# A change to a kernel

A Trainium2 kernel in Tile for eight cores. Each change is traced through the code before it is run; then its result is given, and at the end why.

## The inputs

From the reference program:

~~~python
kernel_name = 'mk_flamingo_gated_d2_seqx_r4_02be8a'
~~~

The reference program's inputs, by name, type and shape, before any split over the cores:

~~~text
x: bfloat16 [4, 512, 256]
ctx_1024: bfloat16 [4, 64, 256]
g_xattn: bfloat16 [2]
g_ffn: bfloat16 [2]
L0_xattn_Wq: bfloat16 [256, 256]
L0_xattn_Wk: bfloat16 [256, 256]
L0_xattn_Wv: bfloat16 [256, 256]
L0_xattn_Wo: bfloat16 [256, 256]
L0_ffn_gate_w: bfloat16 [8, 256]
L0_ffn_W1: bfloat16 [8, 256, 1024]
L0_ffn_b1: bfloat16 [8, 1024]
L0_ffn_W2: bfloat16 [8, 1024, 256]
L0_ffn_b2: bfloat16 [8, 256]
L0_ffn_sW1: bfloat16 [256, 1024]
L0_ffn_sb1: bfloat16 [1024]
L0_ffn_sW2: bfloat16 [1024, 256]
L0_ffn_sb2: bfloat16 [256]
L1_xattn_Wq: bfloat16 [256, 256]
L1_xattn_bq: bfloat16 [256]
L1_xattn_Wk: bfloat16 [256, 256]
L1_xattn_bk: bfloat16 [256]
L1_xattn_Wv: bfloat16 [256, 256]
L1_xattn_bv: bfloat16 [256]
L1_xattn_ln_gamma: bfloat16 [256]
L1_xattn_ln_beta: bfloat16 [256]
L1_ffn_Wr: bfloat16 [256, 8]
L1_ffn_W1: bfloat16 [8, 256, 1024]
L1_ffn_b1: bfloat16 [8, 1024]
L1_ffn_W2: bfloat16 [8, 1024, 256]
L1_ffn_b2: bfloat16 [8, 256]
~~~

## The kernel

This version passes the check below.

~~~python
import concourse.bass as bass
import concourse.tile as tile
from concourse import mybir
from concourse.replica_groups import get_cc_xor_peer_info
F32 = mybir.dt.float32
BF = mybir.dt.bfloat16
U32 = mybir.dt.uint32
ALU = mybir.AluOpType
ACT = mybir.ActivationFunctionType
AX = mybir.AxisListType
I32 = mybir.dt.int32
PE, AC = mybir.EngineType.PE, mybir.EngineType.Activation
NE = 8
RING = 4
MINC = 48
EPS = 1e-5
WARM0 = 16
def input_shard_spec():
    return {
        "x": (("core_a", "core_b"), "hbm", None),
        "ctx_1024": (("core_a", "core_b"), None, None),
    }
def kernel(tc, ins, outs):
    nc = tc.nc
    out = outs[0]
    from contextlib import ExitStack
    with ExitStack() as st:
        cp = st.enter_context(tc.sbuf_pool(name="const", bufs=1))
        wk = st.enter_context(tc.sbuf_pool(name="work", bufs=2))
        hp = st.enter_context(tc.sbuf_pool(name="hid", bufs=3))
        ps = st.enter_context(tc.psum_pool(name="ps", bufs=1))
        def pst(shape, dt, tag, bufs):
            return ps.tile(shape, dt, name=tag, tag=tag, bufs=bufs)
        ones = cp.tile([128, 256], BF, name="ones")
        nc.vector.memset(ones[:], 1.0)
        def keep_warm(n, tag="Y", bufs=2):
            p = pst([128, 256], F32, tag, bufs)
            for _ in range(n):
                nc.tensor.matmul(p[:], lhsT=ones[:, 0:128], rhs=ones[:], start=True, stop=True)
        keep_warm(WARM0)
        ident = cp.tile([128, 128], BF, name="ident")
        nc.gpsimd.memset(ident[:], 0.0)
        nc.gpsimd.affine_select(out=ident[:], in_=ident[:], pattern=[[-1, 128]], compare_op=ALU.not_equal,
                                fill=1.0, base=0, channel_multiplier=1)
        gt = cp.tile([128, 4], BF, name="gt")
        nc.gpsimd.dma_start(out=gt[:, 0:2], in_=ins["g_xattn"][None, :].to_broadcast([128, 2]))
        x_bf = cp.tile([128, 2, 256], BF, name="x_bf")
        ctx_sb = cp.tile([64, 256], BF, name="ctx_sb")
        def loadw(nm, eng):
            t = cp.tile([128, 2, 256], BF, name=nm, tag="wnat", bufs=4)
            eng.dma_start(out=t[:], in_=ins[nm].rearrange("(k p) d -> p k d", p=128))
            return t
        wk0 = loadw("L0_xattn_Wk", nc.sync)
        nc.scalar.dma_start(out=ctx_sb[:], in_=ins["ctx_1024"].rearrange("b s d -> (b s) d"))
        nc.sync.dma_start(out=x_bf[:], in_=ins["x"].rearrange("b (i p) d -> p (b i) d", p=128))
        wv0 = loadw("L0_xattn_Wv", nc.scalar)
        wq0 = loadw("L0_xattn_Wq", nc.sync)
        wo0 = loadw("L0_xattn_Wo", nc.scalar)
        sW = cp.tile([128, 8, 512], BF, name="sW", tag="t8")
        sWf = sW[:].rearrange("p a b -> p (a b)")
        sW1 = sWf[:, 0:2048].rearrange("p (k f) -> p k f", k=2)
        sW2 = sWf[:, 2048:4096].rearrange("p (c d) -> p c d", c=8)
        nc.sync.dma_start(out=sW1, in_=ins["L0_ffn_sW1"].rearrange("(k p) f -> p k f", p=128))
        nc.sync.dma_start(out=sW2, in_=ins["L0_ffn_sW2"].rearrange("(c p) d -> p c d", p=128))
        rowsB = cp.tile([128, 128], BF, name="rowsB")
        nc.vector.memset(rowsB[:], 0.0)
        nc.scalar.dma_start(out=rowsB[10:18, :], in_=ins["L0_ffn_gate_w"][:, 0:128])
        nc.sync.dma_start(out=rowsB[18:26, :], in_=ins["L0_ffn_gate_w"][:, 128:256])
        nc.sync.dma_start(out=rowsB[0:8, :], in_=ins["L0_ffn_sb1"].rearrange("(c p) -> c p", p=128))
        b1 = [cp.tile([8, 1024], BF, name=f"b1_{l}") for l in range(2)]
        b2 = [cp.tile([9, 256], BF, name=f"b2_{l}") for l in range(2)]
        wall = {}
        def loadhalf(l, u, h):
            wall[l, u, h] = t = cp.tile([128, 4, 2048], BF, name=f"wall_{l}_{u}_{h}")
            src = ins[f"L{l}_ffn_W{u}"][4 * h:4 * h + 4]
            if u == 1:
                nc.sync.dma_start(out=t[:].rearrange("p e (k f) -> p (e k) f", k=2),
                                  in_=src.rearrange("e (k p) f -> p (e k) f", p=128))
            else:
                nc.sync.dma_start(out=t[:].rearrange("p e (c d) -> p (e c) d", c=8),
                                  in_=src.rearrange("e (c p) d -> p (e c) d", p=128))
        def load(t, src):
            nc.sync.dma_start(out=t, in_=src)
        bkb = cp.tile([64, 256], BF, name="bkb")
        bvb = cp.tile([64, 256], BF, name="bvb")
        gam = cp.tile([128, 256], BF, name="gam")
        bet = cp.tile([128, 256], BF, name="bet")
        wr = cp.tile([128, 2, 8], BF, name="wr")
        loadhalf(0, 1, 0)
        load(b1[0][:], ins["L0_ffn_b1"][:, :])
        wk1 = loadw("L1_xattn_Wk", nc.sync)
        wv1 = loadw("L1_xattn_Wv", nc.sync)
        load(bkb[:], ins["L1_xattn_bk"][None, :].to_broadcast([64, 256]))
        load(bvb[:], ins["L1_xattn_bv"][None, :].to_broadcast([64, 256]))
        wq1 = loadw("L1_xattn_Wq", nc.sync)
        loadhalf(0, 2, 0)
        load(b2[0][0:8, :], ins["L0_ffn_b2"][:, :])
        load(b2[0][8:9, :], ins["L0_ffn_sb2"][None, :])
        load(b1[1][:], ins["L1_ffn_b1"][:, :])
        load(gam[:], ins["L1_xattn_ln_gamma"][None, :].to_broadcast([128, 256]))
        load(bet[:], ins["L1_xattn_ln_beta"][None, :].to_broadcast([128, 256]))
        load(wr[:], ins["L1_ffn_Wr"].rearrange("(k p) e -> p k e", p=128))
        load(b2[1][0:8, :], ins["L1_ffn_b2"][:, :])
        loadhalf(0, 1, 1)
        loadhalf(0, 2, 1)
        for h in range(2):
            loadhalf(1, 1, h)
            loadhalf(1, 2, h)
        nc.gpsimd.dma_start(out=rowsB[8:10, :], in_=ins["L1_xattn_bq"].rearrange("(c p) -> c p", p=128))
        nc.gpsimd.dma_start(out=gt[:, 2:4], in_=ins["g_ffn"][None, :].to_broadcast([128, 2]))
        iota8 = cp.tile([128, 8], F32, name="iota8")
        nc.gpsimd.iota(iota8[:], pattern=[[1, 8]], base=0, channel_multiplier=0, allow_small_or_imprecise_dtypes=True)
        iotaP = cp.tile([128, 1], F32, name="iotaP")
        nc.gpsimd.iota(iotaP[:], pattern=[[0, 1]], base=0, channel_multiplier=1, allow_small_or_imprecise_dtypes=True)
        mhalf = cp.tile([128, 2], F32, name="mhalf")
        nc.gpsimd.memset(mhalf[:], -0.5)
        bm16 = cp.tile([128, 8, 16], F32, name="bm16")
        nc.gpsimd.memset(bm16[:], 1.0)
        nc.gpsimd.affine_select(out=bm16[:], in_=bm16[:], pattern=[[-16, 8], [0, 16]], compare_op=ALU.is_ge,
                                fill=0.0, base=0, channel_multiplier=1)
        nc.gpsimd.affine_select(out=bm16[:], in_=bm16[:], pattern=[[16, 8], [0, 16]], compare_op=ALU.is_ge,
                                fill=0.0, base=15, channel_multiplier=-1)
        iota1 = cp.tile([128, 256], BF, name="iota1")
        nc.gpsimd.iota(iota1[:], pattern=[[1, 256]], base=1, channel_multiplier=0, allow_small_or_imprecise_dtypes=True)
        upper = cp.tile([128, 128], BF, name="upper")
        nc.gpsimd.memset(upper[:], 1.0)
        nc.gpsimd.affine_select(out=upper[:], in_=upper[:], pattern=[[1, 128]], compare_op=ALU.is_gt,
                                fill=0.0, base=0, channel_multiplier=-1)
        DV = mybir.EngineType.DVE
        ordered = tc.manual_schedule(engines={PE, AC, DV})
        ordered.__enter__()
        warm = cp.tile([128, 1], F32, name="warm")
        nc.scalar.activation(warm[:], ones[:, 0:1], ACT.Gelu)
        tg = cp.tile([128, 4], F32, name="tg")
        tgh = cp.tile([128, 1], F32, name="tgh")
        def copy(eng, dst, src):
            (nc.vector.tensor_copy if eng == "v" else nc.scalar.copy)(dst, src)
        def transp(dst, src_list, eng, rows=128):
            n = len(src_list)
            p = pst([128, n, 128], BF, "tp", 2)
            for i, s in enumerate(src_list):
                nc.tensor.transpose(p[:, i, 0:rows], s, ident[0:rows, 0:rows])
            copy(eng, dst, p[:, :, 0:rows])
        def rstd(mv, nm):
            rs = cp.tile([128, 2], F32, name=f"rs_{nm}")
            ve = wk.tile([128, 2], F32, name="ve", tag="ve")
            nc.vector.tensor_scalar(ve[:], mv[:, :, 1], EPS, None, op0=ALU.add)
            nc.gpsimd.tensor_tensor(rs[:], ve[:], mhalf[:], op=ALU.pow)
            return rs
        def ln_stats(srcs, nm):
            mv = wk.tile([128, 2, 2], F32, name="mv", tag="mv")
            st6 = wk.tile([128, 2, 6], F32, name="bst", tag="bst")
            for i in range(2):
                nc.vector.bn_stats(st6[:, i, :], srcs[i])
            for i in range(2):
                nc.vector.bn_aggr(mv[:, i, :], st6[:, i, :])
            return mv, rstd(mv, nm)
        ctxT = cp.tile([128, 2, 64], BF, name="ctxT")
        transp(ctxT[:], [ctx_sb[:, 0:128], ctx_sb[:, 128:256]], "v", rows=64)
        def wT(w, e0, e1):
            t = cp.tile([128, 2, 256], BF, name="wT", tag="wT", bufs=3)
            for k in range(2):
                transp(t[:, k, :].rearrange("p (j o) -> p j o", j=2),
                       [w[:, j, 128 * k:128 * k + 128] for j in range(2)], e0 if k == 0 else e1)
            return t
        at16 = cp.tile([128, 8192], BF, name="at16", tag="t16")
        def proj(wt, tag):
            p = pst([128, 2, 64], F32, tag, 2)
            for j in range(2):
                for k in range(2):
                    nc.tensor.matmul(p[:, j, :], lhsT=wt[:, k, 128 * j:128 * j + 128], rhs=ctxT[:, k, :],
                                     start=(k == 0), stop=(k == 1))
            return p
        kbd, vbd = (at16[:, o:o + 1024].rearrange("p (j h s) -> p j h s", j=2, h=8) for o in (0, 1024))
        KW = at16[:, 2048:4096].rearrange("p (k j f) -> p k j f", k=2, j=2)
        VW = at16[:, 4096:6144].rearrange("p (q d) -> p q d", q=8)
        wk0T = wT(wk0, "v", "s")
        pk = proj(wk0T, "Y")
        mv, rs = ln_stats([x_bf[:, i, :] for i in range(2)], "a0")
        for j in range(2):
            nc.vector.tensor_tensor(kbd[:, j], pk[:, j, None, :].to_broadcast([128, 8, 64]),
                                    bm16[:, :, 0:1].to_broadcast([128, 8, 64]), op=ALU.mult)
        wv0T = wT(wv0, "s", "s")
        pv = proj(wv0T, "Y")
        vT = cp.tile([128, 2, 64], F32, name="vT")
        nc.scalar.copy(vT[:], pv[:])
        for j in range(2):
            nc.gpsimd.tensor_tensor(vbd[:, j], vT[:, j, None, :].to_broadcast([128, 8, 64]),
                                    bm16[:, :, 0:1].to_broadcast([128, 8, 64]), op=ALU.mult)
        xnk = cp.tile([128, 2, 256], BF, name="xn", tag="xn", bufs=2)
        xnT = cp.tile([128, 2, 256], BF, name="xnT", tag="xnT", bufs=2)
        for i in range(2):
            nc.vector.tensor_scalar(xnk[:, i, :], x_bf[:, i, :], mv[:, i, 0:1], rs[:, i:i + 1],
                                    op0=ALU.subtract, op1=ALU.mult)
        def make_KW(j):
            for k in range(2):
                p = pst([128, 512], F32, "A", 3)
                nc.tensor.matmul(p[:], lhsT=wq0[:, j, 128 * k:128 * k + 128], rhs=kbd[:, j].rearrange("p h s -> p (h s)"),
                                 start=True, stop=True)
                copy("v" if k == 0 else "s", KW[:, k, j, :], p[:])
        make_KW(0)
        for i in range(2):
            transp(xnT[:, :, 128 * i:128 * i + 128], [xnk[:, i, 0:128], xnk[:, i, 128:256]], "v" if i == 0 else "s")
        make_KW(1)
        wo0T = wT(wo0, "v", "v")
        nc.scalar.activation(tg[:, 0:2], gt[:, 0:2], ACT.Tanh)
        vsum = cp.tile([128, 2], F32, name="vsum")
        nc.vector.tensor_reduce(vsum[:], vT[:], axis=AX.X, op=ALU.add)
        vsb = cp.tile([128, 2, 128], BF, name="vsb")
        nc.vector.tensor_copy(vsb[:], vsum[:, :, None].to_broadcast([128, 2, 128]))
        nc.vector.tensor_scalar(tgh[:], tg[:, 0:1], 0.5, None, op0=ALU.mult)
        sgT = cp.tile([128, 8, 256], BF, name="sgT", tag="h4")
        def scores(q):
            p = pst([128, 2, 256], F32, "A", 3)
            for u in range(2):
                pr = 2 * q + u
                j, hh = pr // 4, pr % 4
                for k in range(2):
                    nc.tensor.matmul(p[:, u, :], lhsT=KW[:, k, j, 128 * hh:128 * hh + 128], rhs=xnT[:, k, :],
                                     start=(k == 0), stop=(k == 1))
            nc.scalar.activation(sgT[:, 2 * q:2 * q + 2, :], p[:], ACT.Tanh, scale=0.125)
        def values(q):
            p = pst([128, 2, 256], F32, "Y", 2)
            for u in range(2):
                pr = 2 * q + u
                j, hh = pr // 4, pr % 4
                nc.tensor.matmul(p[:, u, :], lhsT=vbd[:, j].rearrange("p h s -> p (h s)")[:, 128 * hh:128 * hh + 128],
                                 rhs=wo0T[:, j, :], start=True, stop=True)
            nc.vector.tensor_scalar(VW[:, 2 * q:2 * q + 2, :], p[:], tgh[:], None, op0=ALU.mult)
        x1 = cp.tile([128, 2, 256], F32, name="x1", tag="xres", bufs=2)
        ao2 = pst([128, 2, 256], F32, "acc", 1)
        ao = [ao2[:, i, :] for i in range(2)]
        def attend(q):
            for pr in (2 * q, 2 * q + 1):
                for i in range(2):
                    nc.tensor.matmul(ao[i], lhsT=sgT[:, pr, 128 * i:128 * i + 128], rhs=VW[:, pr, :],
                                     start=(pr == 0 and i == 0), stop=(pr == 7 and i == 1))
        scores(0)
        scores(1)
        values(0)
        scores(2)
        values(1)
        scores(3)
        values(2)
        attend(0)
        values(3)
        cB = pst([128, 256], F32, "tp", 2)
        for j in range(2):
            nc.tensor.matmul(cB[:], lhsT=vsb[:, j, :], rhs=wo0T[:, j, :], start=(j == 0), stop=(j == 1))
        xc = cp.tile([128, 2, 256], F32, name="xc", tag="xres", bufs=2)
        for i in range(2):
            nc.vector.scalar_tensor_tensor(xc[:, i, :], cB[:], tgh[:], x_bf[:, i, :], op0=ALU.mult, op1=ALU.add)
        attend(1)
        bTs = cp.tile([128, 128], F32, name="bTs")
        gateT = cp.tile([128, 2, 8], BF, name="gateT")
        transp(bTs[:, None, :], [rowsB[:]], "s")
        nc.gpsimd.tensor_copy(gateT[:], bTs[:, 10:26].rearrange("p (k e) -> p k e", k=2))
        bqT = cp.tile([128, 2], BF, name="bqT")
        nc.gpsimd.tensor_copy(bqT[:], bTs[:, 8:10])
        nc.scalar.activation(tg[:, 2:4], gt[:, 2:4], ACT.Tanh)
        attend(2)
        attend(3)
        def x_make0(i):
            nc.vector.tensor_tensor(x1[:, i, :], xc[:, i, :], ao[i], op=ALU.add)
        M1 = cp.tile([128, 2, 256], BF, name="M1")
        bqB = cp.tile([128, 256], F32, name="bqB")
        gamt = cp.tile([128, 256], F32, name="gamt")
        x1b = cp.tile([128, 2, 256], F32, name="x1b")
        late = []
        def l1_context():
            wts = []
            for nm, w in (("wk1T", wk1), ("wv1T", wv1)):
                t = cp.tile([128, 2, 256], BF, name="wT", tag="wT", bufs=3)
                for k in range(2):
                    transp(t[:, k, :].rearrange("p (j o) -> p j o", j=2),
                           [w[:, j, 128 * k:128 * k + 128] for j in range(2)], "s" if nm == "wk1T" else "v")
                    yield
                wts.append(t)
            kv1 = []
            for nm, wt, bb in (("k1", wts[0], bkb), ("v1", wts[1], bvb)):
                p = pst([64, 256], F32, "tp", 2)
                for k in range(2):
                    nc.tensor.matmul(p[:], lhsT=ctxT[:, k, :], rhs=wt[:, k, :], start=(k == 0), stop=(k == 1))
                t = cp.tile([64, 256], BF, name=nm)
                nc.vector.tensor_tensor(t[:], p[:], bb[:], op=ALU.add)
                kv1.append(t)
                yield
            yield
            kvp = pst([128, 2, 128], F32, "tp", 2)
            for j in range(2):
                nc.tensor.matmul(kvp[:, j, :], lhsT=kv1[0][:, 128 * j:128 * j + 128], rhs=kv1[1][:, 128 * j:128 * j + 128],
                                 start=True, stop=True)
            kvbd = cp.tile([128, 2, 128], BF, name="kvbd")
            for j in range(2):
                nc.vector.scalar_tensor_tensor(kvbd[:, j, :], kvp[:, j, :], 0.25, bm16[:].rearrange("p a b -> p (a b)"),
                                               op0=ALU.mult, op1=ALU.mult)
            yield
            yield
            for k in range(2):
                mp = pst([128, 256], F32, "tp", 2)
                for j in range(2):
                    nc.tensor.matmul(mp[:, 128 * j:128 * j + 128], lhsT=wq1[:, j, 128 * k:128 * k + 128],
                                     rhs=kvbd[:, j, :], start=True, stop=True)
                nc.vector.tensor_copy(M1[:, k, :], mp[:])
                nc.vector.tensor_tensor(M1[:, k, 128 * k:128 * k + 128], mp[:, 128 * k:128 * k + 128], ident[:], op=ALU.add)
                yield
            yield
            cs = pst([128, 256], F32, "tp", 2)
            for k in range(2):
                nc.tensor.matmul(cs[:], lhsT=ones[:, 0:128], rhs=M1[:, k, :], start=(k == 0), stop=(k == 1))
            for k in range(2):
                nc.vector.scalar_tensor_tensor(M1[:, k, :], cs[:], -1.0 / 256, M1[:, k, :], op0=ALU.mult, op1=ALU.add)
            yield
            bqp = pst([128, 2, 128], F32, "tp", 2)
            for j in range(2):
                nc.tensor.matmul(bqp[:, j, :], lhsT=bqT[:, j:j + 1].to_broadcast([128, 128]), rhs=kvbd[:, j, :],
                                 start=True, stop=True)
            nc.vector.tensor_copy(bqB[:], bqp[:].rearrange("p a b -> p (a b)"))
            nc.gpsimd.tensor_scalar(gamt[:], gam[:], tg[:, 1:2], None, op0=ALU.mult)
            bett = cp.tile([128, 256], F32, name="bett", tag="wnat", bufs=4)
            nc.gpsimd.tensor_scalar(bett[:], bet[:], tg[:, 1:2], None, op0=ALU.mult)
            for i in range(2):
                nc.gpsimd.tensor_tensor(x1b[:, i, :], x1[:, i, :], bett[:], op=ALU.add)
            yield
            every = cp.tile([128, 8, 512], BF, name="every", tag="t8")
            nc.gpsimd.memset(every[:].bitcast(F32), 0.0)
            late.append(every)
            yield
        hS = cp.tile([128, 8, 256], BF, name="hS", tag="h4")
        def moe(l, x_in, lag, x_make=None, extra=iter(())):
            def adv(g, n=1):
                for _ in range(n):
                    next(g, None)
            xn = cp.tile([128, 2, 256], BF, name="xn", tag="xn", bufs=2)
            xT = cp.tile([128, 2, 256], BF, name="xnT", tag="xnT", bufs=2)
            mv = wk.tile([128, 2, 2], F32, name="mv", tag="mv")
            for i in range(2):
                if x_make is not None:
                    x_make(i)
                st6 = wk.tile([128, 6], F32, name="bst", tag="bst")
                nc.vector.bn_stats(st6[:], x_in[:, i, :])
                nc.vector.bn_aggr(mv[:, i, :], st6[:])
                nc.vector.tensor_scalar(xn[:, i, :], x_in[:, i, :], mv[:, i, 0:1], None, op0=ALU.subtract)
                transp(xT[:, :, 128 * i:128 * i + 128], [xn[:, i, 0:128], xn[:, i, 128:256]], "s")
                if i == 0 and l == 0:
                    adv(extra, 2)
                    keep_warm(4)
                elif i == 0:
                    keep_warm(6)
            rs = rstd(mv, f"f{l}")
            if l == 1:
                keep_warm(4)
            rw = gateT if l == 0 else wr
            nb = 9 if l == 0 else 8
            def ct(shape, nm, dt=F32):
                return cp.tile(shape, dt, name=f"{nm}{l}")
            hAll = cp.tile([128, RING, 8, 256], BF, name="hAll", tag="t16")
            acc2 = pst([128, 2, 256], F32, "acc", 1)
            acc = [acc2[:, i, :] for i in range(2)]
            def shared():
                xs = cp.tile([128, 2, 256], BF, name="xs", tag="xnT", bufs=2)
                for i in range(2):
                    dg = wk.tile([128, 128], BF, name="dg", tag="dg")
                    nc.scalar.activation(dg[:], ident[:], ACT.Copy, scale=rs[:, i:i + 1])
                    p = pst([128, 2, 128], F32, "A", 3)
                    for k in range(2):
                        nc.tensor.matmul(p[:, k, :], lhsT=xn[:, i, 128 * k:128 * k + 128], rhs=dg[:], start=True, stop=True)
                    nc.scalar.copy(xs[:, :, 128 * i:128 * i + 128], p[:])
                    yield
                for c2 in range(4):
                    p = pst([128, 2, 256], F32, "A", 3)
                    for u in range(2):
                        c = 2 * c2 + u
                        for k in range(2):
                            nc.tensor.matmul(p[:, u, :], lhsT=sW1[:, k, 128 * c:128 * c + 128], rhs=xs[:, k, :],
                                             start=(k == 0), stop=(k == 1))
                    for u in range(2):
                        c = 2 * c2 + u
                        nc.scalar.activation(hS[:, c, :], p[:, u, :], ACT.Gelu, bias=bTs[:, c:c + 1])
                    yield
                for c in range(8):
                    for i in range(2):
                        nc.tensor.matmul(acc[i], lhsT=hS[:, c, 128 * i:128 * i + 128], rhs=sW2[:, c, :],
                                         start=(c == 0 and i == 0), stop=False)
                    yield
            gs = shared() if l == 0 else iter(())
            lp = pst([128, 2, 8], F32, "tp", 2)
            for i in range(2):
                for k in range(2):
                    nc.tensor.matmul(lp[:, i, :], lhsT=xT[:, k, 128 * i:128 * i + 128], rhs=rw[:, k, :],
                                     start=(k == 0), stop=(k == 1))
            adv(gs)
            keep_warm(0 if l == 0 else 8)
            mx = ct([128, 2, 8], "mx")
            mi = ct([128, 2, 8], "mi", U32)
            for i in range(2):
                nc.vector.max(mx[:, i, :], lp[:, i, :])
            for i in range(2):
                nc.vector.max_index(mi[:, i, :], mx[:, i, :], lp[:, i, :])
            m = ct([128, 2, 2, 8], "m", BF)
            nc.vector.tensor_tensor(m[:], iota8[:, None, None, :].to_broadcast([128, 2, 2, 8]),
                                    mi[:, :, 0:2, None].to_broadcast([128, 2, 2, 8]), op=ALU.is_equal)
            msum = ct([128, 2, 8], "msum", BF)
            nc.vector.tensor_tensor(msum[:], m[:, :, 0, :], m[:, :, 1, :], op=ALU.add)
            pp = pst([128, 3, 8], F32, "tp", 2)
            nc.tensor.matmul(pp[:, 2, :], lhsT=ones[:, 0:128], rhs=msum[:, 0, :], start=True, stop=False)
            nc.tensor.matmul(pp[:, 2, :], lhsT=ones[:, 0:128], rhs=msum[:, 1, :], start=False, stop=True)
            nc.tensor.matmul(pp[:, 0, :], lhsT=upper[:], rhs=msum[:, 0, :], start=True, stop=True)
            nc.tensor.matmul(pp[:, 1, :], lhsT=upper[:], rhs=msum[:, 1, :], start=True, stop=False)
            nc.tensor.matmul(pp[:, 1, :], lhsT=ones[:, 0:128], rhs=msum[:, 0, :], start=False, stop=True)
            adv(gs)
            bb = ct([128, 8, 8], "bb")
            bbp = pst([128, 8, 8], F32, "Y", 2)
            for c in range(8):
                nc.tensor.matmul(bbp[:, c, :], lhsT=b1[l][:, 128 * c:128 * c + 128], rhs=ident[0:8, 0:8], start=True, stop=True)
            copy("v" if l == 0 else "s", bb[:], bbp[:])
            dd = ct([128, 2, 1], "dd")
            nc.gpsimd.tensor_tensor(dd[:], mx[:, :, 0:1], mx[:, :, 1:2], op=ALU.subtract)
            nc.gpsimd.tensor_tensor(dd[:, :, 0], dd[:, :, 0], rs[:], op=ALU.mult)
            th = ct([128, 2, 1], "th")
            nc.scalar.activation(th[:], dd[:], ACT.Tanh, scale=0.5)
            ww = ct([128, 2, 2], "ww")
            nc.gpsimd.tensor_scalar(ww[:, :, 0:1], th[:], 0.5, 0.5, op0=ALU.mult, op1=ALU.add)
            nc.gpsimd.tensor_scalar(ww[:, :, 1:2], th[:], -0.5, 0.5, op0=ALU.mult, op1=ALU.add)
            pos1 = ct([128, 2, 8], "pos1")
            nc.vector.scalar_tensor_tensor(pos1[:], pp[:, 0:2, :], 1.0, msum[:], op0=ALU.add, op1=ALU.mult)
            cnt = ct([128, 8], "cnt")
            cols = ct([128, 8], "cols", I32)
            nc.vector.tensor_scalar(cols[:], pp[:, 2, :], float(MINC), None, op0=ALU.max)
            cols1 = ct([128, 8], "cols1", I32)
            nc.vector.tensor_scalar(cols1[:], pp[:, 2, :], 1.0, None, op0=ALU.max)
            off9 = ct([128, 9], "off9")
            nc.gpsimd.memset(off9[:, 0:1], 0.0)
            offi = ct([128, 8], "offi", I32)
            comb = cp.tile([128, 2, 9], BF, name=f"comb{l}")
            nc.gpsimd.memset(comb[:], 1.0)
            mw = ct([128, 2, 2, 8], "mw")
            nc.gpsimd.tensor_tensor(mw[:], m[:], ww[:, :, :, None].to_broadcast([128, 2, 2, 8]), op=ALU.mult)
            nc.gpsimd.tensor_tensor(comb[:, :, 0:8], mw[:, :, 0, :], mw[:, :, 1, :], op=ALU.add)
            adv(gs)
            ys = [pst([128, 2, 256], F32, "Y", 2) for _ in range(2)]
            for h in range(4):
                nc.tensor.matmul(ys[h // 2][:, h % 2, :], lhsT=ones[:, 0:128], rhs=ones[:], start=True, stop=True)
            if l == 1:
                keep_warm(5, "A", 3)
            def load(src, engines, lo, hi):
                return nc.values_load_multi_w_load_instructions(
                    src, engines=engines, min_val=lo, max_val=hi,
                    skip_runtime_bounds_check_because="counts and running counts of at most 256 and 512 choices")[1]
            def one_hot(e, marked=True):
                S = wk.tile([128, 2, 256], BF, name="S", tag="S", bufs=2)
                for i in range(2):
                    o, a = S[:, i, :], iota1[:]
                    if marked:
                        o, a = o.shape_from_register(dv1[e]), a.shape_from_register(dv1[e])
                    nc.vector.tensor_scalar(o, a, pos1[:, i, e:e + 1], rs[:, i:i + 1], op0=ALU.is_equal, op1=ALU.mult)
                return S
            pe1 = [nc.tensor.shape_register(e) for e in range(8)]
            ac1 = [nc.scalar.shape_register(e) for e in range(8)]
            dv1 = [nc.vector.shape_register(e) for e in range(8)]
            dv2 = [nc.vector.shape_register(8 + e) for e in range(8)]
            pe2 = [nc.tensor.shape_register(8 + e) for e in range(8)]
            S0 = one_hot(0, marked=False)
            nv = load(cols[0:1, 0:8], [PE, DV], MINC, 256)
            nw = load(cols1[0:1, 0:8], [PE, AC], 1, 256)
            def shapes(eng, regs, vals, e, tail=()):
                eng.move_shape(regs[e:e + 4], [[(1, vals[x]), *tail] for x in range(e, e + 4)])
            for e in (0, 4):
                shapes(nc.tensor, pe1, nv, e)
                shapes(nc.scalar, ac1, nw, e)
            shapes(nc.vector, dv2, nv, 0, [(256, 2)])
            cT = cp.tile([9, 2, 128], BF, name=f"cT{l}")
            def bias_rows():
                cTp = pst([9, 2, 128], BF, "tp", 2)
                for i in range(2):
                    nc.tensor.transpose(cTp[0:nb, i, :], comb[:, i, 0:nb], ident[:])
                nc.vector.tensor_copy(cT[0:nb], cTp[0:nb])
                yield
                for i in range(2):
                    nc.tensor.matmul(acc[i], lhsT=cT[0:nb, i, :], rhs=b2[l][0:nb, :], start=(l == 1 and i == 0), stop=False)
                yield
            gb = bias_rows()
            yc = [cp.tile([128, 768], BF, name=f"yc{l}_{h}", tag=f"yc{h}") for h in range(2)]
            ST = cp.tile([128, 4, 256], BF, name=f"ST{l}", tag="ST")
            ov = []
            def scatter_weights():
                nc.vector.tensor_copy(cnt[:], pp[:, 2, :])
                yield
                nc.vector.tensor_tensor_scan(off9[:, 1:9], cnt[:], cnt[:], 0.0, op0=ALU.add, op1=ALU.bypass)
                yield
                nc.vector.tensor_copy(offi[:], off9[:, 0:8])
                key = ct([128, 2, 8], "key")
                nc.vector.tensor_tensor(key[:], pos1[:], off9[:, None, 0:8].to_broadcast([128, 2, 8]), op=ALU.add)
                yield
                jk = ct([128, 2, 2, 8], "jk")
                nc.vector.tensor_tensor(jk[:], m[:], key[:, :, None, :].to_broadcast([128, 2, 2, 8]), op=ALU.mult)
                yield
                kk = ct([128, 2, 2, 2], "kk")
                nc.vector.tensor_reduce(kk[:, 0], jk[:], axis=AX.X, op=ALU.add)
                yield
                nc.vector.tensor_scalar(kk[:, 1], kk[:, 0], -256.0, None, op0=ALU.add)
                ov.extend(load(offi[0:1, 0:8], [DV, AC], 0, 512))
                yield
                Sws = [wk.tile([128, 2, 256], BF, name="Sw", tag="Sw", bufs=2) for _ in range(2)]
                def make(hf, i, eng):
                    tg2 = "swt" if eng is nc.gpsimd else "swd"
                    t1 = wk.tile([128, 256], BF, name=tg2, tag=tg2, bufs=1)
                    for k, o in ((0, Sws[hf][:, i, :]), (1, t1[:])):
                        eng.tensor_scalar(o, iota1[:], kk[:, hf, i, k:k + 1], ww[:, i, k:k + 1],
                                          op0=ALU.is_equal, op1=ALU.mult)
                    eng.tensor_tensor(Sws[hf][:, i, :], Sws[hf][:, i, :], t1[:], op=ALU.add)
                make(0, 0, nc.gpsimd)
                make(0, 1, nc.gpsimd)
                make(1, 0, nc.gpsimd)
                for _ in range(8):
                    yield
                make(1, 1, nc.vector)
                for _ in range(13):
                    yield
                for j in range(4):
                    STp = pst([128, 2, 128], BF, "tp", 2)
                    for i in range(2):
                        nc.tensor.transpose(STp[:, i, :], Sws[j // 2][:, i, 128 * (j % 2):128 * (j % 2) + 128], ident[:])
                    nc.vector.tensor_copy(ST[:, j, :], STp[:].rearrange("p i t -> p (i t)"))
                    yield
                    yield
            gw = scatter_weights()
            def w1_steps(e):
                hb = hAll[:, e % RING]
                S = S0 if e == 0 else one_hot(e)
                yield
                xg = pst([128, 2, 256], F32, "tp", 2)
                for h in range(2):
                    for i in range(2):
                        nc.tensor.matmul(xg[:, h, :].shape_from_register(pe1[e]), lhsT=xn[:, i, 128 * h:128 * h + 128],
                                         rhs=S[:, i, :].shape_from_register(pe1[e]), start=(i == 0), stop=(i == 1))
                xgT = wk.tile([128, 2, 256], BF, name="xgT", tag="xgT", bufs=2)
                nc.vector.tensor_copy(xgT[:].shape_from_register(dv2[e]), xg[:].shape_from_register(dv2[e]))
                yield
                for c2 in range(4):
                    p = pst([128, 2, 256], F32, "A", 3)
                    for u in range(2):
                        c = 2 * c2 + u
                        for k in range(2):
                            nc.tensor.matmul(p[:, u, :].shape_from_register(pe1[e]),
                                             lhsT=wall[l, 1, e // 4][:, e % 4, 1024 * k + 128 * c:1024 * k + 128 * c + 128],
                                             rhs=xgT[:, k, :].shape_from_register(pe1[e]), start=(k == 0), stop=(k == 1))
                    for u in range(2):
                        c = 2 * c2 + u
                        nc.scalar.activation(hb[:, c, :].shape_from_register(ac1[e]), p[:, u, :].shape_from_register(ac1[e]),
                                             ACT.Gelu, bias=bb[:, c, e:e + 1])
                    yield
            def w2_steps(e):
                hb = hAll[:, e % RING]
                y = ys[e % 2]
                for h in range(2):
                    for c in range(8):
                        o = 256 * c + 128 * h
                        nc.tensor.matmul(y[:, h, :].shape_from_register(pe2[e]), lhsT=wall[l, 2, e // 4][:, e % 4, o:o + 128],
                                         rhs=hb[:, c, :].shape_from_register(pe2[e]), start=(c == 0), stop=(c == 7))
                        if c % 2:
                            yield
                nc.vector.tensor_copy(yc[0][:, bass.ds(ov[e], 256)], y[:, 0, :])
                if e < 6:
                    nc.vector.tensor_copy(yc[1][:, bass.ds(ov[e], 256)], y[:, 1, :])
                else:
                    nc.scalar.copy(yc[1][:, bass.ds(ov[e], 256)], y[:, 1, :])
                yield
            g1 = [w1_steps(e) for e in range(8)]
            g2 = [w2_steps(e) for e in range(8)]
            adv(g1[0], 2)
            shapes(nc.vector, dv1, nv, 0)
            adv(g1[1])
            shapes(nc.vector, dv2, nv, 4, [(256, 2)])
            shapes(nc.vector, dv1, nv, 4)
            shapes(nc.tensor, pe2, nw, 0)
            shapes(nc.tensor, pe2, nw, 4)
            for _ in range(3):
                adv(gs)
                adv(extra)
            for t in range(8 + lag):
                b2i = t - lag
                for q in range(4):
                    if t < 8:
                        adv(g1[t])
                        adv(gs)
                    if l == 1 and t < 2:
                        for h in range(2 - t):
                            nc.tensor.matmul(ys[1][:, h, :], lhsT=ones[:, 0:128], rhs=ones[:], start=True, stop=True)
                    if q == 1 and t + 1 < 8:
                        adv(g1[t + 1])
                    if 0 <= b2i < 8:
                        adv(g2[b2i], 2)
                    if q == 2 and t + 2 < 8:
                        adv(g1[t + 2])
                    adv(gw)
                    if q % 2 == 0:
                        adv(extra)
                if 0 <= b2i < 8:
                    adv(g2[b2i])
                if t < 2:
                    adv(gb)
                    adv(gs, 4)
            adv(extra, 100)
            def slots(j):
                yt = pst([128, 256], BF, "tp", 2)
                for h in range(2):
                    nc.tensor.transpose(yt[:, 128 * h:128 * h + 128], yc[h][:, 128 * j:128 * j + 128], ident[:])
                ysb = wk.tile([128, 256], BF, name="ysb", tag="ysb", bufs=2)
                copy("v" if j % 2 == 0 else "s", ysb[:], yt[:])
                return ysb
            def scatter(j, ysb):
                for i in range(2):
                    nc.tensor.matmul(acc[i], lhsT=ST[:, j, 128 * i:128 * i + 128], rhs=ysb[:], start=False,
                                     stop=(j == 3 and i == 1))
            keep_warm(6, "A", 3)
            yb = [slots(0), slots(1)]
            keep_warm(3, "A", 3)
            for j in range(4):
                scatter(j, yb[j])
                if j < 2:
                    yb.append(slots(j + 2))
            return acc
        ctx = l1_context()
        keep_warm(5)
        acc = moe(0, x1, lag=2, x_make=x_make0, extra=ctx)
        x2h = cp.tile([128, 2, 256], BF, name="x2h", tag="xn", bufs=2)
        x2t = cp.tile([128, 2, 256], F32, name="x2t", tag="h4")
        x2b = cp.tile([128, 2, 256], F32, name="x2b", tag="xres", bufs=2)
        xT1 = cp.tile([128, 2, 256], BF, name="xnT", tag="xnT", bufs=2)
        pa = pst([128, 2, 256], F32, "A", 3)
        chain = tc.manual_schedule(engines={mybir.EngineType.Pool})
        chain.__enter__()
        for i in range(2):
            nc.vector.scalar_tensor_tensor(x2h[:, i, :], acc[i], tg[:, 2:3], x1[:, i, :], op0=ALU.mult, op1=ALU.add)
        for i in range(2):
            transp(xT1[:, :, 128 * i:128 * i + 128], [x2h[:, i, 0:128], x2h[:, i, 128:256]], "s")
        for i in range(2):
            for k in range(2):
                nc.tensor.matmul(pa[:, i, :], lhsT=xT1[:, k, 128 * i:128 * i + 128], rhs=M1[:, k, :],
                                 start=(k == 0), stop=(k == 1))
        keep_warm(30)
        mv, rs1 = ln_stats([x2h[:, i, :] for i in range(2)], "a1")
        for i in range(2):
            nc.scalar.activation(x2t[:, i, :], acc[i], ACT.Copy, scale=tg[:, 2:3])
            nc.gpsimd.tensor_tensor(x2b[:, i, :], x2t[:, i, :], x1b[:, i, :], op=ALU.add)
        w = [cp.tile([128, 256], F32, name="w", tag="wT", bufs=3) for i in range(2)]
        for i in range(2):
            nc.vector.scalar_tensor_tensor(w[i][:], pa[:, i, :], rs1[:, i:i + 1], bqB[:], op0=ALU.mult, op1=ALU.add)
        mv, rs2 = ln_stats([w[i][:] for i in range(2)], "b1")
        x3 = cp.tile([128, 2, 256], F32, name="x3", tag="xres", bufs=2)
        for i in range(2):
            nc.vector.scalar_tensor_tensor(w[i][:], w[i][:], mv[:, i, 0:1], gamt[:], op0=ALU.subtract, op1=ALU.mult)
        def x_make1(i):
            nc.vector.scalar_tensor_tensor(x3[:, i, :], w[i][:], rs2[:, i:i + 1], x2b[:, i, :], op0=ALU.mult, op1=ALU.add)
        chain.__exit__(None, None, None)
        acc = moe(1, x3, lag=2, x_make=x_make1)
        mine = cp.tile([128, 2, 256], BF, name="mine", tag="xnT", bufs=2)
        for i in range(2):
            nc.vector.scalar_tensor_tensor(mine[:, i, :], acc[i], tg[:, 3:4], x3[:, i, :], op0=ALU.mult, op1=ALU.add)
        ordered.__exit__(None, None, None)
        every = late[0]
        minef = mine[:].rearrange("p i d -> p (i d)")
        with tc.collective(replica_groups=[list(range(8))], shared_outs=[every[:]], sems=1) as cc:
            for arm in tc.SwitchCoreId([mybir.EngineType.Pool], n=128):
                rank = arm.logical % 8
                if rank:
                    to = get_cc_xor_peer_info(arm.logical, rank)
                    cc.remote_dma(every[:, rank, :], minef, remote_sem=cc.sems[0], pid=to.peer_pid,
                                  routing_id=to.peer_routing_id, dma_engine_mask=to.peer_dma_mask)
                else:
                    cc.wait_entry_barrier(synchronizes=[every[:]])
                    n = sum(bin(get_cc_xor_peer_info(arm.logical + r, r).peer_dma_mask).count("1") for r in range(1, 8))
                    cc.wait_inc(cc.sems[0], n, acquire=[every[:]])
        ov = out.rearrange("b (h i p) d -> p (b h) i d", h=2, p=128)
        nc.sync.dma_start(out=ov[:, 0], in_=mine[:])
        for q, (lo, hi) in enumerate(((1, 3), (3, 5), (5, 8))):
            (nc.scalar if q % 2 == 0 else nc.sync).dma_start(
                out=ov[:, lo:hi], in_=every[:, lo:hi, :].rearrange("p r (i d) -> p r i d", i=2))
~~~

## The check

Each version is built for the chip and then run in the instruction-level simulator with its race detector on. The run must end, and the outputs must be finite and agree with the reference within bounds. A version can fail by a data race, a semaphore race, a deadlock, NaN or inf, wrong values, a read of memory that it has not written, or a refusal by the build. The simulator fills memory that was never written with NaN and refuses most reads of bytes that still belong to an earlier tile. Tile gives a tile its slot at its first write; tiles of one tag take their slots in the order in which the code first writes them, while other ready work may be reordered; a deadlock over slots is found when the kernel is built.

## Change 1, to the kernel above

~~~diff
--- before.py
+++ after.py
@@ -1,3 +1,4 @@
+from concourse.dve_ops import TENSOR_SCALAR_MUL_SAT
 import concourse.bass as bass
 import concourse.tile as tile
 from concourse import mybir
@@ -33,6 +34,7 @@
             return ps.tile(shape, dt, name=tag, tag=tag, bufs=bufs)
         ones = cp.tile([128, 256], BF, name="ones")
         nc.vector.memset(ones[:], 1.0)
+        ysem = tc.alloc_semaphore("ysem", fresh=True)
         def keep_warm(n, tag="Y", bufs=2):
             p = pst([128, 256], F32, tag, bufs)
             for _ in range(n):
@@ -390,7 +392,7 @@
                     nc.tensor.matmul(lp[:, i, :], lhsT=xT[:, k, 128 * i:128 * i + 128], rhs=rw[:, k, :],
                                      start=(k == 0), stop=(k == 1))
             adv(gs)
-            keep_warm(0 if l == 0 else 8)
+            keep_warm(2 if l == 0 else 8)
             mx = ct([128, 2, 8], "mx")
             mi = ct([128, 2, 8], "mi", U32)
             for i in range(2):
@@ -410,10 +412,13 @@
             nc.tensor.matmul(pp[:, 1, :], lhsT=ones[:, 0:128], rhs=msum[:, 0, :], start=False, stop=True)
             adv(gs)
             bb = ct([128, 8, 8], "bb")
-            bbp = pst([128, 8, 8], F32, "Y", 2)
+            bbp = pst([128, 8, 8], F32, "A", 3)
             for c in range(8):
                 nc.tensor.matmul(bbp[:, c, :], lhsT=b1[l][:, 128 * c:128 * c + 128], rhs=ident[0:8, 0:8], start=True, stop=True)
-            copy("v" if l == 0 else "s", bb[:], bbp[:])
+            if l == 1:
+                nc.scalar.copy(bb[:], bbp[:])
+            else:
+                keep_warm(1)
             dd = ct([128, 2, 1], "dd")
             nc.gpsimd.tensor_tensor(dd[:], mx[:, :, 0:1], mx[:, :, 1:2], op=ALU.subtract)
             nc.gpsimd.tensor_tensor(dd[:, :, 0], dd[:, :, 0], rs[:], op=ALU.mult)
@@ -461,6 +466,8 @@
             dv2 = [nc.vector.shape_register(8 + e) for e in range(8)]
             pe2 = [nc.tensor.shape_register(8 + e) for e in range(8)]
             S0 = one_hot(0, marked=False)
+            if l == 0:
+                nc.vector.tensor_copy(bb[:], bbp[:])
             nv = load(cols[0:1, 0:8], [PE, DV], MINC, 256)
             nw = load(cols1[0:1, 0:8], [PE, AC], 1, 256)
             def shapes(eng, regs, vals, e, tail=()):
@@ -480,7 +487,7 @@
                     nc.tensor.matmul(acc[i], lhsT=cT[0:nb, i, :], rhs=b2[l][0:nb, :], start=(l == 1 and i == 0), stop=False)
                 yield
             gb = bias_rows()
-            yc = [cp.tile([128, 768], BF, name=f"yc{l}_{h}", tag=f"yc{h}") for h in range(2)]
+            yc = cp.tile([128, 2, 768], BF, name=f"yc{l}", tag="yc")
             ST = cp.tile([128, 4, 256], BF, name=f"ST{l}", tag="ST")
             ov = []
             def scatter_weights():
@@ -499,7 +506,7 @@
                 nc.vector.tensor_reduce(kk[:, 0], jk[:], axis=AX.X, op=ALU.add)
                 yield
                 nc.vector.tensor_scalar(kk[:, 1], kk[:, 0], -256.0, None, op0=ALU.add)
-                ov.extend(load(offi[0:1, 0:8], [DV, AC], 0, 512))
+                ov.extend(load(offi[0:1, 0:8], [DV], 0, 512))
                 yield
                 Sws = [wk.tile([128, 2, 256], BF, name="Sw", tag="Sw", bufs=2) for _ in range(2)]
                 def make(hf, i, eng):
@@ -560,11 +567,10 @@
                                          rhs=hb[:, c, :].shape_from_register(pe2[e]), start=(c == 0), stop=(c == 7))
                         if c % 2:
                             yield
-                nc.vector.tensor_copy(yc[0][:, bass.ds(ov[e], 256)], y[:, 0, :])
-                if e < 6:
-                    nc.vector.tensor_copy(yc[1][:, bass.ds(ov[e], 256)], y[:, 1, :])
-                else:
-                    nc.scalar.copy(yc[1][:, bass.ds(ov[e], 256)], y[:, 1, :])
+                with tc.tile_critical(name=f"yc{l}_{e}", no_gpsimd_drain=True, done={(ysem, 2): [yc, y]}):
+                    for h in range(2):
+                        nc.vector.custom_op(TENSOR_SCALAR_MUL_SAT, out=yc[:, h, bass.ds(ov[e], 256)].shape_from_register(dv1[e]),
+                                            in0=y[:, h, :].shape_from_register(dv1[e]), s0=1.0, s1=1.0, imm2=3.0e38).then_inc(ysem)
                 yield
             g1 = [w1_steps(e) for e in range(8)]
             g2 = [w2_steps(e) for e in range(8)]
@@ -605,7 +611,7 @@
             def slots(j):
                 yt = pst([128, 256], BF, "tp", 2)
                 for h in range(2):
-                    nc.tensor.transpose(yt[:, 128 * h:128 * h + 128], yc[h][:, 128 * j:128 * j + 128], ident[:])
+                    nc.tensor.transpose(yt[:, 128 * h:128 * h + 128], yc[:, h, 128 * j:128 * j + 128], ident[:])
                 ysb = wk.tile([128, 256], BF, name="ysb", tag="ysb", bufs=2)
                 copy("v" if j % 2 == 0 else "s", ysb[:], yt[:])
                 return ysb
~~~

### Trace

1. Hunks in order.
 - An import of `TENSOR_SCALAR_MUL_SAT`.
 - `ysem` is allocated once, ahead of both layers.
 - `keep_warm(0 ...)` becomes 2 for layer 0 (tag "Y").
 - `bbp` moves from tag "Y" (2 slots) to "A" (3 slots). For layer 0 its evacuation is replaced at that place by `keep_warm(1)`.
 - Layer 0's `bb` copy now follows `S0 = one_hot(0, marked=False)` on the Vector engine.
 - `yc` becomes one tile [128, 2, 768] BF instead of two of [128, 768].
 - `ov` is loaded on DV only, no longer on AC.
 - The two evacuations of `y` become two custom ops in a critical section, with `dv1[e]` shapes and `ysem` increments.
 - `slots` reads `yc[:, h, ...]`.

2. Filler matmuls. `keep_warm(2)` and `keep_warm(1)` write a fresh "Y" tile with `start=True` and nobody reads it. Could they strand `ys`? Both "Y" slots go to `ys` afterwards, and the earlier filler tiles have only TensorE accesses, so their release depends on TensorE alone. Layer 0 takes no other "Y" tile until `keep_warm(30)`, which comes after the last read of `ys`. No waiter stands behind a later instruction of its own queue.

3. `bbp` on "A", layer 0. `[128, 8, 8]` F32 is 256 bytes, within one bank. Order of first writes on "A":
 - `shared` i=0 at the first `adv(gs)`;
 - `shared` i=1 at the second;
 - `bbp`;
 - `c2=0` at the third `adv(gs)`, after `comb`;
 - `c2=1` and `c2=2` in the three-trip loop, with `c2=3` on its last trip.
 With three slots, `c2=0` takes the slot of i=0 and `c2=1` that of i=1, both freed by `nc.scalar.copy(xs...)`. `c2=2` takes `bbp`'s slot and waits for the moved `tensor_copy(bb[:], bbp[:])`.

4. Can that wait close a cycle? Ahead of the copy on the Vector queue stand `pos1`, `cols`, `cols1` and `S0`. These need `pp`, `msum` and `rs`, all produced before `bbp` or on Pool, and none needs `c2=2`. The TensorE register loads need `cols` and `cols1`, written by Vector earlier than the copy. So Vector reaches the copy without any TensorE instruction later than `c2=1`, and the wait ends.

5. Is `bb` read before it is written? Its first reader is `bias=bb[:, c, e:e + 1]` in the third step of `w1_steps(0)`, taken inside the `t` loop. The copy is traced before `adv(g1[0], 2)`. For layer 1, `nc.scalar.copy(bb[:], bbp[:])` stays at the old place, and `keep_warm(5, "A", 3)` follows it. `pa`, also on "A", is last read when `w` is formed, before the second `moe`.

6. `yc` space: 2·768·2 = 3072 bytes per partition, the same as two tiles of 1536. The reader slices `yc[:, h, 128*j:128*j+128]`, a plain [128, 128] operand.

7. `ov` on DV only: `nc.scalar.copy(yc[1]...)` was the only ACT user, and it is removed. `ov` is filled on the sixth step of `gw`, which falls in `t = 1`. The first use is at the end of `w2_steps(0)`, reached by the ninth advance at `t = 2`. Eight yields come from 2 halves × 4 odd `c`, so that advance runs the copies.

8. Width of the evacuation. Previously 256 columns were written; now `dv1[e]` gives `nv = max(count, 48)`. Does any column in 0..511 that `slots` reads remain unwritten? The counts sum to 256·2 = 512 and `off9` is their running sum, so expert e owns [off, off+count) and writes at least that. With counts such as 60, 10, 70: e=0 writes 0..59, e=1 writes 60..107 (own 60..69, rest surplus), and e=2 writes 70..139, overwriting the surplus. The last expert may reach past 511: the furthest empty start is 512, ending at 560, below 768; the loose bound 512+256 is exactly 768. All 512 columns are covered, and surplus is replaced because experts go in ascending order, with successive criticals tied through `yc`.

9. Source columns. `pe2` uses `nw = max(count, 1)`, while 48 columns may be read. Are those written? The `ys` fill multiplies `ones` by `ones` over all 256 columns of both halves, and layer 1 repeats it for `ys[1]`, only for `t < 2`. Columns beyond the count hold 128.0 or an older expert's results: finite. `first_mm` clears the written bits and not the data, as the Trainium skill's page on PSUM says, so the read remains defined.

10. Are the `dv1` registers set? `shapes(nc.vector, dv1, nv, 0)` and `shapes(nc.vector, dv1, nv, 4)` are both traced before the `t` loop. Layer 1 rewrites them only after all layer 0 uses on the same queue. The shape is `(1, n)`, one free dimension, matching both `y[:, h, :]` and the `yc` slice. Source and destination take the same register, so the element count matches exactly; the skill's Vector page on write accounting says a mismatch hangs.

11. Legality of the custom op: a Vector read of F32 PSUM and a write of BF into SBUF, one tensor input. With `s0=1.0, s1=1.0, imm2=3.0e38` the name indicates a product clipped at a huge bound, thus identity. Its body is not printed, so nothing contrary can be read from it.

12. The critical section. `done={(ysem, 2): [yc, y]}`, with two `.then_inc(ysem)`, one per `h`. Per expert the semaphore rises by 2: 2 after e=0, 16 after e=7, 32 after layer 1. Could a TensorE rewrite of `y` for e+2 begin before both reads? The declaration names `y`, and 2 counts both ops, so a waiter needs both. The same holds for the `yc` transposes and the next critical's overlapping write. Could a foreign increment satisfy a wait? Only Vector increments `ysem`, in queue order, and successive criticals are tied through `yc`. How `done` rebases 2 for the second and later criticals is a builder line not printed.

13. Do the two ops within one critical conflict? They write `yc[:, 0]` and `yc[:, 1]`, disjoint, and both read the one bank of `y` from one engine. TensorE is then writing the other `ys` tile, another bank.

14. Weighing. No step produced a fault. The riskiest access is the narrowed write into `yc` with the read of at least 48 columns of `y`; it is closed by counts summing to 512 and by the 256-column fill of `ys`. What remains are unprinted parts: the custom op's body, a register offset together with a shape register, and the handling of `done`. The forecast is a pass, the residual risk lying in a builder refusal or the semaphore accounting.

Verdict before the run: it passes the check (chance of passing: 72 in 100).

### Result

The version passed the check.

## Why change 1 passed

A near version produced NaN or inf:

~~~text
concourse.bass_interp.WorkerFailure: Worker process crashed during simulation: 1 (exit code 1), 2 (exit code 1), 3 (exit code 1), 4 (exit code 1), 5 (exit code 1), 6 (exit code 1), 7 (exit code 1), 8 (exit code 1)
Worker 1 raised bass_rust.NonfiniteError: tp_1220 has 16384 nan elements, 50%
(The other workers' errors are in this exception's `raised`, and on stderr.)
~~~

From that version to this one:

~~~diff
--- before.py
+++ after.py
@@ -568,7 +568,8 @@
                         if c % 2:
                             yield
-                with tc.tile_critical(name=f"yc{l}_{e}", no_gpsimd_drain=True, done={(ysem, 1): [yc, y]}):
-                    nc.vector.custom_op(TENSOR_SCALAR_MUL_SAT, out=yc[:, :, bass.ds(ov[e], 256)].shape_from_register(dv2[e]),
-                                        in0=y[:].shape_from_register(dv2[e]), s0=1.0, s1=1.0, imm2=3.0e38).then_inc(ysem)
+                with tc.tile_critical(name=f"yc{l}_{e}", no_gpsimd_drain=True, done={(ysem, 2): [yc, y]}):
+                    for h in range(2):
+                        nc.vector.custom_op(TENSOR_SCALAR_MUL_SAT, out=yc[:, h, bass.ds(ov[e], 256)].shape_from_register(dv1[e]),
+                                            in0=y[:, h, :].shape_from_register(dv1[e]), s0=1.0, s1=1.0, imm2=3.0e38).then_inc(ysem)
                 yield
             g1 = [w1_steps(e) for e in range(8)]
~~~

The riskiest spot is the evacuation of `y` into the merged `yc`, because the two tensors step differently between halves. `y` is [128, 2, 256], so its halves lie 256 elements apart. `yc` is [128, 2, 768], so its halves lie 768 apart.

The passing version slices `h` in the access (`yc[:, h, bass.ds(ov[e], 256)]`) and uses `dv1[e]`, filled by `shapes(nc.vector, dv1, nv, ...)` as the single pair (1, n), where n is the count raised to at least 48. The half then comes from the address.

The near version used `dv2[e]`, filled with the tail `[(256, 2)]`. The register's shape, as its code shows, carries step 256. That suits `y`, but in `yc` it puts the second half at offset + 256 inside half 0. Nearly all of `yc[:, 1]` stays unwritten.

The message fits: a `yt` tile [128, 256] has 32768 elements, and 16384 NaN is exactly one 128 by 128 block, likely the transpose of `yc[:, 1]`. The message names the "tp" tile and not the writer. The rule comes from the code: a shape register's step must be that of the tensor it shapes. What the near version would give on a chip is not run.

All 512 columns are written because the counts sum to 512 and `off9` is their running sum; surplus columns within them are replaced because the experts ascend, with successive criticals tied through `yc`.

The trace in hindsight. The forecast was right. Step 10 decided it: "The shape is `(1, n)`, one free dimension, matching both" operands, which is the property the near version lacked. Steps 6 and 8 supplied the rest: the size of `yc` and the coverage of columns 0 to 511.



Step 11 rested on an unprinted operation body and step 12 on the unprinted handling of `done`. The pass settles both for the simulator, along with a register offset used together with a shape register. It settles nothing about the chip, which is not run.

To carry over. When tiles are merged and an access is shaped by a register, compare every step stored in that register with the stride of each tensor it is applied to, source and destination separately.
